# A change to a kernel

A Trainium2 kernel in raw Bass. Each change is traced through the code before it is run; then its result is given, and at the end why.

## The inputs

From the reference program:

~~~python
kernel_name = 'mk_adj_resnorm_d1_adj_128_269211'
_drawn_inputs = setup_inputs
def setup_inputs(seed: int = 0):
    np.random.seed(seed)
    _w = jnp.asarray
    def _rec_inputs():
        import jax
        import jax.numpy as jnp
        _gk = jax.random.key(seed)
        x = -9.806e-05 + 1 * jax.random.normal(jax.random.fold_in(_gk, 1), (8192, 128), jnp.float32)
        _a = jax.random.bernoulli(jax.random.fold_in(_gk, 2), 0.00390625, (8192, 8192))
        _a = jnp.logical_or(_a, jnp.eye(8192, dtype=bool))
        _af = _a.astype(jnp.float32)
        _af = _af * jax.random.uniform(jax.random.fold_in(_gk, 3), (8192, 8192), jnp.float32, 0.05, 1)
        adj = _af
        return x, adj
    x, adj = _rec_inputs()
    def _L0_gnn_setup():
        import jax, jax.numpy as jnp
        import numpy as np
        def _lap_mul(A, x):
            d = 1.0 / jnp.sqrt(jnp.sum(A, axis=-1))
            return d[:, None] * (A @ (d[:, None] * x))
        key = jax.random.key(seed)
        k1, k2, k3, k4, k5, k6 = jax.random.split(key, 6)
        N, D_IN, D_OUT = (4096, 128, 128)
        x = jax.random.normal(k1, (N, D_IN), dtype=jnp.float32)
        A = jax.random.uniform(k2, (N, N), dtype=jnp.float32)
        s1 = 1.0 / np.sqrt(D_IN)
        W1 = jax.random.uniform(k3, (D_IN, D_OUT), minval=-s1, maxval=s1, dtype=jnp.float32)
        b1 = jax.random.uniform(k4, (D_OUT,), minval=-s1, maxval=s1, dtype=jnp.float32)
        W2 = jax.random.uniform(k5, (D_IN, D_OUT), minval=-s1, maxval=s1, dtype=jnp.float32)
        b2 = jax.random.uniform(k6, (D_OUT,), minval=-s1, maxval=s1, dtype=jnp.float32)
        return {'x': x, 'A': A, 'W1': W1, 'b1': b1, 'W2': W2, 'b2': b2, 'sigma': 1, 'k': 4}
    _L0_gnn_all = _L0_gnn_setup()
    _L0_gnn_in = {k: v for k, v in _L0_gnn_all.items() if k in ('W1', 'b1', 'W2', 'b2', )}
    del _L0_gnn_all
    return {
        "x": x,
        "adj": adj,
        "L0_gnn_W1": _L0_gnn_in["W1"],
        "L0_gnn_b1": _L0_gnn_in["b1"],
        "L0_gnn_W2": _L0_gnn_in["W2"],
        "L0_gnn_b2": _L0_gnn_in["b2"],
    }
def setup_inputs(seed=0):
    import zlib
    import numpy as np
    out = dict(_drawn_inputs(seed))
    spreads = {}
    factors = {}
    for name, (base, spread) in spreads.items():
        noise = np.random.default_rng([zlib.crc32(name.encode()), seed]).standard_normal(out[name].shape)
        drawn = base * np.exp(spread * noise) if base else spread * noise
        out[name] = jnp.asarray(drawn.astype(out[name].dtype))
    for name, factor in factors.items():
        out[name] = (out[name] * factor).astype(out[name].dtype)
    return out
~~~

## The kernel

This version passes the check below. Parts that the changes do not touch are left out, as marked.

~~~python
import itertools
import numpy as np
import concourse.bass as bass
from concourse import mybir
from contextlib import ExitStack
F32 = mybir.dt.float32
F32R = mybir.dt.float32r
U32 = mybir.dt.uint32
ALU = mybir.AluOpType
ACT = mybir.ActivationFunctionType
AX = mybir.AxisListType.X
N, D, P = 8192, 128, 128
T = N // P
BC = 512
B = N // BC
TB = BC // P
KNN, TOP = 4, 8
GT = 8
G = T // GT
HB = 9
EC = 2 * BC
NE = N // EC
SQH = B // 2
SLOTS_A, SLOTS_B = 14, 4
SLOTS_2, SLOTS_X = 6, 2
SLOTS_END = (0, 1, 2, 3, SLOTS_2, SLOTS_2 + B // TB)
SLOTS_Y = {16: 2 * B // 4, 17: 3 * B // 4}
X_FROM = {14: 2 * B // 4, 15: 3 * B // 4}
STREAM_END = 12
ORDER_2 = (0, B - 1, B - 2) + tuple(range(1, B - 2))
YB = 7
SUMS_EARLY = 2
STEP_2 = 3
LOW_AT = 10
ROW_BANKS = (2, 0, 3)
DEFER = (0, 1, 2, 3, 4, 4, 4, 3, 1, 0, 0, 0, 0, 0, 0, 0)
AHEAD = 3
RAW_T = 6
BY_POOL = 2
RESTS = 2
LIGHTS, HEAVIES = range(HB), range(HB, B)
LAST = (G - 1) * GT // TB
FIN = (0, 1, 9, 2, 10, 3, 11, 4, 5, 12, 6, 7, 13, 8, 14, 15)
FIN_AT = (22, 28, 34, 41, 48, 55, 62, 69, 76, 83, 90, 97, 103, 109, 115, 123)
OPEN_T, SUM_AFTER, ACC_AT = 6, 4, (9, 20, 40)
SLOT = TB * BC
PT = 2
PIECE = PT * BC
PIECES = GT // PT
PRE = GT // 2
ROWS_X, XH = (10, 11, 12), PRE * 2 // TB
ROWS_0 = (*range(HB), *ROWS_X)
CUTS, BANKS = 7, 2
SEEDED = (3, 4, 5, 6, 7, 2, 1)
SEED_ORDER = (2, 1, 3, 4, 5, 6, 7)
ROUND_AHEAD = 2
PLAIN_TILES = 2
LN_EPS, D2_EPS, SLOPE = 1e-5, 1e-10, 0.1
C_ID, C_WIN = 0, P
WIN = P + 2 * (SQH - 1)
C_E = C_WIN + WIN
C_MASK = C_E + SQH * P
C_ALL = C_MASK + 2
def constants():
    c = np.zeros((P, C_ALL), np.float32)
    c[:, C_ID:C_ID + P] = np.eye(P)
    c[:, C_WIN + 2 * (SQH - 1):C_WIN + 2 * SQH] = -0.5
    for k in range(SQH):
        c[2 * k:2 * k + 2, C_E + k * P:C_E + (k + 1) * P] = 1.0
    c[0::2, C_MASK] = 1.0
    c[1::2, C_MASK + 1] = 1.0
    return c
def held(b):
    return range(b - DEFER[b], b)
def plan_ab():
    loads, products, closed = [], [], {}
    for b in range(B):
        keep = [q for q in range(b + 1, B) if b in held(q)]
        low = list(range(b))
        high = [q for q in range(b + 1, B) if q not in keep]
        order = []
        while low or high:
            more_high = len(high) * (len(order) + 1) > 0 and len(high) >= len(low)
            order.append((high if more_high else low).pop(0))
        order += keep[::-1] + [b]
        loads.append(order)
    for b in range(B):
        on_arrival = [q for q in loads[b] if q < b]
        ahead = sum(q < b - 1 for q in loads[b][:AHEAD + 1])
        late = [] if b == 0 else [(b - 1, b - 1)] + [(r, b - 1) for r in reversed(held(b - 1))]
        products.append([(b, q) for q in on_arrival[:ahead]] + late + [(b, q) for q in on_arrival[ahead:]])
    products.append([(B - 1, B - 1)] + [(r, B - 1) for r in held(B - 1)])
    two = [(b, q) for b in ORDER_2 for q in range(b + 1, B) if b not in held(q)]
    return loads, products, two
def first_h(b):
    return LAST if b in LIGHTS else XH if b in ROWS_X else 0
def plan_tail():
    lights = [(b, h) for b in LIGHTS for h in range(LAST, B)]
    quads = [(HB, h) for h in range(OPEN_T)]
    for h in range(OPEN_T, LAST):
        quads += [lights.pop(0), (HB, h)]
    quads += [(HB, h) for h in range(LAST, B)]
    for b in HEAVIES[1:]:
        for h in range(first_h(b), B):
            if h in (B // 3, 2 * B // 3) and lights:
                quads.append(lights.pop(0))
            quads.append((b, h))
    return quads
def build(nc, x, at, W1, b1, W2, b2, consts, out, xs_dram, xh_dram, xl_dram, acc_dram):
    loads, products, two = plan_ab()
    one = [(b, q) for b in range(B) for q in loads[b]]
    n_one = len(one)
    tail = plan_tail()
    load_at = {bq: n for n, bq in enumerate(one)}
    flat = [bq for part_ in products for bq in part_]
    prod_at = {bq: n + 1 for n, bq in enumerate(flat)}
    closed = {b: max(prod_at[bq] for bq in flat if bq[0] == b) for b in range(B)}
    def left(n):
        b, q = one[n]
        if (b, q) not in prod_at:
            return n + 2
        return n + 3 if q < b else B * (q + 1) + AHEAD + 4
    n_slots = SLOTS_A + SLOTS_X + len(SLOTS_Y)
    slot_of, turn_of, before_of, now = [], [], [], [None] * n_slots
    uses = [0] * n_slots
    def next_slot(n, may):
        def free_at(k):
            if now[k] is None:
                return -1
            if n >= n_one and now[k] < n_one and k in X_FROM:
                return n_one + SLOTS_B + 1
            return left(now[k]) if now[k] < n_one else now[k] + 3
        return min((free_at(k), k) for k in may)[1]
    for n in range(n_one + len(two)):
        if n < n_one - STREAM_END:
            k = next_slot(n, [*range(SLOTS_A), *(k for k, b in SLOTS_Y.items() if left(n) <= B * (b + 1)),
                              *(k for k, b in X_FROM.items() if left(n) <= B * b)])
        elif n < n_one:
            k = next_slot(n, SLOTS_END)
        else:
            k = next_slot(n, [*range(SLOTS_B), *range(SLOTS_A, SLOTS_A + SLOTS_X)])
        slot_of.append(k)
        before_of.append(now[k])
        uses[k] += 1
        turn_of.append(16 * uses[k])
        now[k] = n
    last_in = {}
    for n in range(n_one):
        last_in[slot_of[n]] = n
    ctx = ExitStack()
    with ctx:
        top_of = {"next": -(-nc.sbuf_base // 64) * 64}
        def sb(name, shape, dt=F32, at=None):
            if at is None:
                at = top_of["next"]
                top_of["next"] += -(-int(np.prod(shape[1:])) * 4 // 64) * 64
            top_of[name] = at
            return nc.alloc_sbuf_tensor_at(name, shape, dt, offset=at)
        def sem(name):
            return ctx.enter_context(nc.semaphore(name))
        R1 = sb("R1", [P, 2 * N])
        R2 = sb("R2", [P, N])
        ring = sb("ring", [P, SLOTS_B, TB, BC])
        zh = sb("zh", [P, N], F32R)
        zl = sb("zl", [P, N], F32R)
        sqn = sb("sqn", [P, 2, BC], F32R)
        sel = sb("sel", [P, SQH, P], F32R)
        zst = sb("zst", [P, 2, 2, P], F32R)
        ident = sb("ident", [P, P])
        w1 = sb("w1", [P, D])
        w2 = sb("w2", [P, D])
        b1r = sb("b1r", [P, D])
        b2r = sb("b2r", [P, D])
        masks = sb("masks", [P, 2])
        ones = sb("ones", [P, 1])
        rowsum = sb("rowsum", [P, T])
        dsc = sb("dsc", [P, T])
        sq = sb("sq", [P, T])
        d2s = sb("d2s", [P, T])
        sval_t = sb("sval_t", [P, T * KNN])
        tiny = sb("tiny", [P, 5, GT])
        xs = R1[:, 0:N].rearrange("p (t d) -> p t d", d=D)
        cache = sb("cache", [P, SLOTS_A - SLOTS_2, TB, BC], at=top_of["zh"])
        slots_a = [ring[:, k] for k in range(SLOTS_B)]
        slots_a += [R1[:, N + k * SLOT:N + (k + 1) * SLOT].rearrange("p (k c) -> p k c", c=BC) for k in range(2)]
        slots_a += [cache[:, k] for k in range(SLOTS_A - SLOTS_2)]
        slots_a += [R1[:, k * SLOT:(k + 1) * SLOT].rearrange("p (k c) -> p k c", c=BC) for k in (2, 3)]
        slots_a += [R2[:, b * BC:b * BC + SLOT].rearrange("p (k c) -> p k c", c=BC) for b in SLOTS_Y.values()]
        total = R1[:, N + 2 * SLOT:N + 3 * SLOT]
        tmp = R1[:, 2 * N - SLOT:2 * N]
        half = tmp[:, 0:2 * BC]
        part = tmp[:, 3 * BC:4 * BC]
        e_raw = tmp[:, 0:SQH * P]
        y = tmp[:, 0:BC]
        zn = tmp[:, BC:2 * BC].rearrange("p (j d) -> p j d", j=TB)
        window = tmp[:, 2 * BC:2 * BC + WIN]
        junk = tmp[:, 2 * BC + 256:2 * BC + 256 + P]
        z2 = tmp[:, 3 * BC:4 * BC]
        score = [R1[:, 0:N], R1[:, N:2 * N]]
        cuts = [sb(f"cut{k}", [P, PT, BC], F32R, at=top_of["ring"] + k * PIECE * 4) for k in range(CUTS)]
        raws = [sb(f"raw{k}", [P, PT, BC], at=top_of[f"cut{k}"]) for k in range(CUTS)]
        xgh = sb("xgh", [P, GT, D], F32R, at=top_of["ring"] + CUTS * PIECE * 4)
        nxgh = sb("nxgh", [P, GT, D], F32R)
        row_1 = sb("row_1", [P, 2, BC])
        acc = R2[:, 0:HB * BC]
        sq_row = {c: R2[:, i * EC:(i + 1) * EC].rearrange("p (b c) -> p b c", b=2) for i, c in enumerate(SEEDED[:-2])}
        over_sq = sb("over_sq", [P, 2, 2, BC], at=top_of["sqn"])
        sq_row[2], sq_row[1] = over_sq[:, :, 1], row_1[:, :, :]
        at_ = [max(HB * BC, (len(SEEDED) - 2) * EC)]
        def cut(n):
            at_[0] += n
            return R2[:, at_[0] - n:at_[0]]
        xg = cut(GT * D).rearrange("p (j d) -> p j d", j=GT)
        flush = cut(BC)
        top = cut(GT * TOP).rearrange("p (j m) -> p j m", j=GT)
        place = cut(GT * TOP).bitcast(U32).rearrange("p (j m) -> p j m", j=GT)
        pairs = cut(GT * 2).rearrange("p (j m) -> p j m", j=GT)
        dist = cut(GT * KNN).rearrange("p (j m) -> p j m", j=GT)
        near = cut(GT * KNN).rearrange("p (j m) -> p j m", j=GT)
        sval = sval_t[:, :].rearrange("p (t m) -> p t m", t=T)
        sidx = cut(T * KNN).bitcast(U32).rearrange("p (t m) -> p t m", t=T)
        assert at_[0] + GT * D <= N
        xgl = sb("xgl", [P, GT, D], F32R, at=top_of["R2"] + 4 * at_[0])
        acc_x2 = sb("acc_x2", [P, len(ROWS_X) - 1, BC], at=top_of["xgl"])
        acc_x = [R2[:, HB * BC:(HB + 1) * BC]] + [acc_x2[:, i] for i in range(len(ROWS_X) - 1)]
        xsh = sb("xsh", [P, T, D], F32R, at=top_of["zh"])
        xsl = sb("xsl", [P, T, D], F32R, at=top_of["zl"])
        over1 = top_of["R1"] + 4 * N
        ah_2 = [sb(f"ah_2{k}", [P, TB, BC], F32R, at=over1 + k * SLOT * 4) for k in range(2)]
        al_2 = [sb(f"al_2{k}", [P, TB, BC], F32R, at=top_of["R1"] + k * SLOT * 4) for k in range(2)]
        x_last = sb("x_last", [P, 2, 2, TB, D], F32R, at=over1 + 2 * SLOT * 4)
        def half_of_xs(part, q):
            if q >= B - 2:
                return x_last[:, q - (B - 2), part]
            return (xsh, xsl)[part][:, q * TB:(q + 1) * TB]
        spare = R2[:, (B - 1) * BC:B * BC]
        raw_t = [R1[:, k * SLOT:(k + 1) * SLOT].rearrange("p (k c) -> p k c", c=BC) for k in range(3)]
        for name, where in (("raw_sq", top_of["sqn"]), ("raw_z", top_of["zl"] + 3 * SLOT * 4),
                            ("raw_ring", top_of["ring"] + 3 * SLOT * 4)):
            raw_t.append(sb(name, [P, TB, BC], at=where)[:, :, :])
        def low_tile(t):
            return xsl[:, t] if t < (G - 2) * GT else xsh[:, t + GT]
        ah_t = [sb(f"ah_t{k}", [P, TB, BC], F32R, at=top_of["ring"] + k * SLOT * 4) for k in range(2)]
        al_t = [sb("al_t0", [P, TB, BC], F32R, at=top_of["ring"] + 2 * SLOT * 4),
                sb("al_t1", [P, TB, BC], F32R, at=top_of["R1"] + 3 * SLOT * 4)]
        bt = [N]
        def cut1(n):
            bt[0] += n
            return R1[:, bt[0] - n:bt[0]]
        gx = [cut1(TB * KNN * D).rearrange("p (j m d) -> p j m d", j=TB, m=KNN) for _ in range(2)]
        gs = [cut1(BC).rearrange("p (j d) -> p j d", j=TB) for _ in range(2)]
        yf = [cut1(BC) for _ in range(2)]
        xb = [cut1(BC).rearrange("p (j d) -> p j d", j=TB) for _ in range(2)]
        res = [cut1(BC).rearrange("p (j d) -> p j d", j=TB) for _ in range(2)]
        small = sb("small", [P, 2 * TB * (6 + 2 + 1 + 1)])
        ct = [0]
        def cut2(n):
            ct[0] += n
            return small[:, ct[0] - n:ct[0]]
        stats = [cut2(TB * 6).rearrange("p (j s) -> p j s", j=TB) for _ in range(2)]
        mv = [cut2(TB * 2).rearrange("p (j s) -> p j s", j=TB) for _ in range(2)]
        rstd = [cut2(TB) for _ in range(2)]
        shift = [cut2(TB) for _ in range(2)]
        PS = ctx.enter_context(nc.psum_tensor("PS", [P, 8, BC], F32))
        gate = sem("gate")
        s_const = sem("s_const")
        s_x = [sem(f"s_x{b}") for b in range(B)]
        ld_a = [sem(f"ld_a{s}") for s in range(n_slots)]
        const_ok = sem("const_ok")
        rows_added = sem("rows_added")
        part_ok = sem("part_ok")
        summed = sem("summed")
        prod1 = sem("prod1")
        sums_read = sem("sums_read")
        root_ok = sem("root_ok")
        xs_ok = sem("xs_ok")
        y_saved = sem("y_saved")
        prod2 = sem("prod2")
        xh_ok = sem("xh_ok")
        xl_ok = sem("xl_ok")
        rnd_2 = sem("rnd_2")
        al_ok = sem("al_ok")
        y_ok = sem("y_ok")
        zraw = sem("zraw")
        zn_ok = sem("zn_ok")
        sq_ok = sem("sq_ok")
        zt = sem("zt")
        z2_ok = sem("z2_ok")
        zl_ok = sem("zl_ok")
        sqs = sem("sqs")
        sqn_ok = sem("sqn_ok")
        dve = sem("dve")
# ... lines 293 to 315 left out
        ld_b = [sem(f"ld_b{s}") for s in range(CUTS)]
# ... lines 317 to 322 left out
        rest = [sem(f"rest{s}") for s in range(CUTS)]
# ... lines 324 to 362 left out
        def refine(link, eng, r, y0, a, y1):
# ... lines 364 to 366 left out
            link(eng.tensor_scalar(a, a, -0.5, 1.5, ALU.mult, ALU.add))
# ... lines 368 to 376 left out
        bank_2 = {b: ROW_BANKS[i % len(ROW_BANKS)] for i, b in enumerate(filled)}
        row_of_bank = {b: filled[i - len(ROW_BANKS)] for i, b in enumerate(filled) if i >= len(ROW_BANKS)}
# ... lines 379 to 387 left out
        for n, (b, q) in enumerate(two):
            last_quad[b] = n + 1
        CHAIN = 9
        def is_seeded(first, j, c):
            return c in SEEDED and not (first and j < PLAIN_TILES)
# ... lines 393 to 405 left out
        place_of = {u: n for n, u in enumerate(halved)}
# ... lines 407 to 419 left out
        NP, NP0, LATE, LATE_IN, GAP = HB * PIECES, len(ROWS_0) * PIECES, 10, 18, 7
# ... lines 421 to 461 left out
        def units_before(g):
            return 0 if is_first(g) else HB * g + (2 * len(ROWS_0) - HB)
# ... lines 464 to 467 left out
        def source_of(n):
            g, b, p = place_of_piece(n)
            half = p % (TB // PT) * PT
            return at[b, g * (GT // TB) + p // (TB // PT), :, half:half + PT, :]
# ... lines 472 to 487 left out
        def _(sp):
# ... lines 489 to 496 left out
            for n, (b, q) in enumerate(one + two):
# ... lines 498 to 523 left out
            for n in range(N_PIECES):
                g = group_of[n]
                if n >= CUTS:
                    sp.wait_ge(prodb, n - CUTS + 1)
                sp.dma_start(raws[n % CUTS][:, :, :], source_of(n)).then_inc(ld_b[n % CUTS], 16)
# ... lines 529 to 559 left out
            for u in range(RAW_T, len(tail)):
                for g in range(3, G - 1):
                    if u == tail.index((HB, g * GT // TB)) - 1:
                        load_xs(g)
                for k, at_u in enumerate(ACC_AT):
                    if u == at_u:
                        sp.wait_ge(s_acc, 16 * units_before(G - 1))
                        if k == 0:
                            sp.dma_start(acc_x[0], acc_dram[HB]).then_inc(s_acc_x, 16)
                            sp.dma_start(acc_x2[:, :, :], acc_dram[HB + 1:].rearrange("b p c -> p b c"))\
                              .then_inc(s_acc_x, 16)
                        lights = slice(k * HB // len(ACC_AT), (k + 1) * HB // len(ACC_AT))
# ... lines 572 to 576 left out
        def _(pe):
# ... lines 578 to 634 left out
            for n, (b, q) in enumerate(two):
                first, last = n == last_quad[b] - ends_of[b], n == last_quad[b] - 1
# ... lines 637 to 647 left out
                for k in range(TB):
                    i = pe.matmul(bank, half_of_xs(0, q)[:, k], al_2[n % 2][:, k],
                                  start=False, stop=last and k == TB - 1)
# ... lines 651 to 658 left out
            def scores(g, j, c, first):
# ... lines 660 to 666 left out
                if first and j == PLAIN_TILES and c == 0:
                    pe.wait_ge(sq_row_ok, len(SEEDED))
                if on_seed:
                    pe.wait_ge(seeded, len(SEEDED) * (GT * g + j - PLAIN_TILES) + SEED_ORDER.index(c) + 1)
# ... lines 671 to 689 left out
            def squares_row(i):
                c = SEEDED[i]
                before = [k for k in range(i) if SEEDED[k] % 3 == c % 3]
                if before:
                    pe.wait_ge(sq_row_ok, before[-1] + 1)
                else:
                    pe.wait_ge(copied, PLAIN_TILES * NE)
# ... lines 697 to 700 left out
            def first_half(n):
# ... lines 702 to 708 left out
                for kk in range(PT):
                    t = p * PT + kk
                    pe.matmul(bank, xgh[:, t], cuts[n % CUTS][:, kk], start=opens(n) and kk == 0, stop=False,
                              skip_group_check=True)
                    i = pe.matmul(bank, xgl[:, t], cuts[n % CUTS][:, kk], start=False, stop=False,
                                  skip_group_check=True)
                i.then_inc(ah_read, 1)
            def second_half(n):
# ... lines 717 to 719 left out
                pe.wait_ge(rest[n % CUTS], 16 * (n // CUTS + 1))
                for kk in range(PT):
                    i = pe.matmul(PS[:, 4 + unit(n) % BANKS], nxgh[:, p * PT + kk], cuts[n % CUTS][:, kk],
                                  start=False, stop=closes(n) and kk == PT - 1, skip_group_check=True)
                i.then_inc(prodb, 1)
            def group_pe(g):
                for j in range(GT):
                    for c in range(NE):
# ... lines 728 to 737 left out
                        if is_first(g) and (j, c) == (PLAIN_TILES - 1, NE - 1):
                            for i in range(len(SEEDED)):
# ... lines 740 to 750 left out
            def quad(u):
                b, h = tail[u]
                light = b in LIGHTS
                bank = PS[:, 2 + b % 2] if light else PS[:, (b - HB) % 2]
                first, last = h == first_h(b), h == B - 1
# ... lines 756 to 760 left out
                elif first and not light and b >= HB + 2:
                    pe.wait_ge(yf_heavy, b - HB - 1)
                if plain[u]:
                    pe.wait_ge(xg_ok, chain_of(G - 1, False))
                    pe.wait_ge(ld_t[u % RAW_T], 16 * (u // RAW_T + 1))
                    for k in range(TB):
                        i = pe.matmul(bank, xg[:, (h * TB + k) % GT], raw_t[u % RAW_T][:, k],
                                      start=from_zero and k == 0, stop=last and k == TB - 1,
# ... lines 769 to 785 left out
            def gathered(f):
                light = FIN[f] in LIGHTS
                bank = PS[:, 4 + f % 2] if light else PS[:, (FIN[f] - HB) % 2]
# ... lines 789 to 812 left out
        def _(act):
# ... lines 814 to 828 left out
            for b in range(B):
                if b == B - 1:
                    for q in halves[:-2]:
                        high_half(q)
                act.wait_ge(sums_read, b + 1)
                act.activation(tiny[:, 0, 0:TB], rowsum[:, b * TB:(b + 1) * TB], ACT.Sqrt).then_inc(root_ok, 1)
                if b == B - 1:
                    round_2(0)
                    for q in halves[-2:]:
                        high_half(q)
                    round_2(1)
                while saved < B and all(q <= b for r, q in flat if r == saved):
                    act.wait_ge(prod1, closed[saved])
                    for k, first in SLOTS_Y.items():
                        if first == saved:
                            free_of_stage_1(act, k)
                    act.activation(R2[:, saved * BC:(saved + 1) * BC], PS[:, saved % YB], ACT.Copy)\
                       .then_inc(y_saved, 1)
                    saved += 1
                if b < B - 1:
                    act.wait_ge(xs_ok, b + 1)
            def z_squares(pi):
                b = blocks2[pi]
                act.wait_ge(zn_ok, pi + 1)
                for j in range(TB):
                    if pi + j:
                        act.wait_ge(sq_ok, TB * pi + j)
                    act.activation(junk, zn[:, j], ACT.Square,
                                   accum_out=sq[:, b * TB + j:b * TB + j + 1]).then_inc(sq_ok, 1)
            def z_split(pi):
                b = blocks2[pi]
                act.wait_ge(zt, pi + 1)
                act.activation(zh[:, b * BC:(b + 1) * BC], PS[:, 5], ACT.Copy)
                if pi >= 1:
                    act.wait_ge(sqs, pi)
                act.activation(z2, PS[:, 5], ACT.Square).then_inc(z2_ok, 1)
            for n in range(2, len(two)):
                round_2(n)
                for pi in range(B):
                    if n == made[pi] + 5:
                        z_split(pi)
                    if n == made[pi] + 4:
                        z_squares(pi)
            z_squares(B - 3)
            z_split(B - 3)
            z_squares(B - 2)
            def s_of_distances(g, early_part=False):
                lo, hi = part_of(g, early_part)
                act.wait_ge(dist_ok, chain_of(g, early_part))
                act.activation(dist[:, lo:hi], dist[:, lo:hi], ACT.Sqrt).then_inc(act3, 1)
                act.wait_ge(act3, chain_of(g, early_part))
                act.activation(near[:, lo:hi], dist[:, lo:hi], ACT.Exp, scale=-0.5).then_inc(near_ok, 1)
            def root_of_sums(g, early_part=False):
                lo, hi = part_of(g, early_part)
                act.wait_ge(r2_ok, chain_of(g, early_part))
                act.activation(tiny[:, 1, lo:hi], tiny[:, 0, lo:hi], ACT.Sqrt).then_inc(root2_ok, 1)
            def flush_unit(w):
                act.wait_ge(prodb, last_of[w] + 1)
                if w:
                    act.wait_ge(s_acc, 16 * w)
                act.activation(flush, PS[:, 4 + w % BANKS], ACT.Copy, scale=-1.0).then_inc(flushed, 1)
            def copy_squares(i):
                act.wait_ge(y_ok, B)
                act.wait_ge(sq_rows, i + 1)
                act.activation(sq_row[SEEDED[i]], pair(False, 0, SEEDED[i]), ACT.Copy).then_inc(sq_row_ok, 1)
            def seed(c):
                act.activation(pair(False, 0, c), sq_row[c], ACT.Copy).then_inc(seeded, 1)
            def group_act(g):
                first = isinstance(g, int) and g == 0
                for j in range(GT):
                    for c in range(NE):
                        if c == 0 and not (first and j < 2):
                            act.wait_ge(placed, GT * g + j - 1)
                        if c == 0 and first and j == 0:
                            act.wait_ge(prod2, len(two))
                            act.wait_ge(xl_ok, len(halves))
                        if c == 0 and first and j == 1:
                            act.wait_ge(sqs, B)
                        act.wait_ge(gram, NE * (GT * g + j) + c + 1)
                        act.activation(score[j % 2][:, c * EC:(c + 1) * EC].rearrange("p (b c) -> p b c", b=2),
                                       pair(first, j, c), ACT.Copy).then_inc(copied, 1)
                        if first and (j, c) == (PLAIN_TILES - 1, NE - 1):
                            for i in range(len(SEEDED)):
                                copy_squares(i)
                            act.wait_ge(sq_row_ok, len(SEEDED))
                            for k in SEED_ORDER[:2]:
                                seed(k)
                        if first and (j, c) == (0, 0):
                            z_split(B - 2)
                            z_squares(B - 1)
                        if first and (j, c) == (0, 1):
                            z_split(B - 1)
                        if not first and (j, c) == (1, 3):
                            s_of_distances(g - 1)
                        if not first and (j, c) == (1, 6):
                            root_of_sums(g - 1)
                        if first and (j, c) == (PRE + 1, 3):
                            s_of_distances(g, True)
                        if first and (j, c) == (PRE + 1, 6):
                            root_of_sums(g, True)
                        if c + 3 in SEEDED and not (first and j < PLAIN_TILES):
                            act.wait_ge(copied, NE * (GT * g + j) + c + 1)
                            seed(c + 3)
                        last = is_last(g) and j == GT - 1
                        if (c - 5 in (0, 2)) and not (first and j < PLAIN_TILES) and not last:
                            act.wait_ge(copied, NE * (GT * g + j) + c + 1)
                            seed(2 if c == 5 else 1)
                        for w in flush_at[(g * GT + j) * NE + c]:
                            flush_unit(w)
            for g in range(G):
                group_act(g)
            for w in flush_at[CHUNKS]:
                flush_unit(w)
            act.wait_ge(prodb, N_PIECES)
            def round_t(u):
                act.wait_ge(ld_t[u % RAW_T], 16 * (u // RAW_T + 1))
                wait_halves_free(act, u)
                act.activation(ah_t[place_of[u] % 2][:, :, :], raw_t[u % RAW_T], ACT.Copy).then_inc(rnd_t, 1)
            def load_xb(f):
                if f >= 2:
                    act.wait_ge(out_ok, f - 1)
                act.dma_start(xb[f % 2], x[:, FIN[f] * TB:(FIN[f] + 1) * TB]).then_inc(s_xb[f % 2], 16)
            def weigh(f, j):
                act.wait_ge(s_gx[f % 2][j], 16 * KNN * (f // 2 + 1))
                t = FIN[f] * TB + j
                for m in range(KNN):
                    i = act.activation(gx[f % 2][:, j, m], gx[f % 2][:, j, m], ACT.Copy, scale=sval[:, t, m:m + 1])
                i.then_inc(wt_ok, 1)
            def heavy_y(f):
                act.wait_ge(u_ok, f + 1)
                if f >= 2:
                    act.wait_ge(v_ok, f - 1)
                act.activation(yf[f % 2], PS[:, (FIN[f] - HB) % 2], ACT.Copy).then_inc(yf_heavy, 1)
            def root_var(f):
                act.wait_ge(var_ok, f + 1)
                act.activation(rstd[f % 2], mv[f % 2][:, :, 1], ACT.Sqrt).then_inc(std_ok, 1)
            def normalize(f):
                act.wait_ge(shift_ok, f + 1)
                if f >= 2:
                    act.wait_ge(s_out[f % 2], 16 * (f // 2))
                for j in range(TB):
                    i = act.activation(res[f % 2][:, j], xb[f % 2][:, j], ACT.Identity,
                                       bias=shift[f % 2][:, j:j + 1], scale=rstd[f % 2][:, j:j + 1])
                i.then_inc(out_ok, 1)
            def store(f):
                act.wait_ge(out_ok, f + 1)
                act.dma_start(out[:, FIN[f] * TB:(FIN[f] + 1) * TB], res[f % 2]).then_inc(s_out[f % 2], 16)
            def seed_heavy(i):
                act.wait_ge(s_acc_x, 32)
                if ROWS_X[i] - 2 in HEAVIES:
                    act.wait_ge(yf_heavy, n_heavy[FIN.index(ROWS_X[i] - 2)])
                act.activation(PS[:, (ROWS_X[i] - HB) % 2], acc_x[i], ACT.Copy).then_inc(acc_seeded, 1)
            for u in range(len(tail)):
                if not plain[u]:
                    round_t(u)
                for i, b in enumerate(ROWS_X):
                    if u == (FIN_AT[FIN.index(b - 2)] + 2 if b - 2 in HEAVIES else FIN_AT[0] - 8):
                        seed_heavy(i)
                if u == BY_POOL:
                    s_of_distances(G - 1)
                if u == BY_POOL + 1:
                    root_of_sums(G - 1)
                    act.wait_ge(placed, T)
                for f in range(B):
                    if u == FIN_AT[f] - 3:
                        load_xb(f)
                    if 0 <= u - FIN_AT[f] + 7 < TB:
                        weigh(f, u - FIN_AT[f] + 7)
                    if u == FIN_AT[f] + 1 and FIN[f] in HEAVIES:
                        heavy_y(f)
                    if u == FIN_AT[f] + 6:
                        root_var(f)
                    if u == FIN_AT[f] + 8:
                        normalize(f)
                        store(f)
            heavy_y(B - 1)
            root_var(B - 1)
            normalize(B - 1)
            store(B - 1)
            for k in range(2):
                act.wait_ge(s_out[k], 16 * B // 2)
        @block.gpsimd
        def _(pool):
            def stationary(g, j, first):
                if not (first and j < 2):
                    pool.wait_ge(gram, NE * (GT * g + j - 1))
                    hold(pool)
                t = (GT * g + j) * P
                pool.tensor_copy(zst[:, j % 2, 0], zh[:, bass.ds(t, P)]).then_inc(st_ok, 1)
                pool.tensor_copy(zst[:, j % 2, 1], zl[:, bass.ds(t, P)]).then_inc(st_ok, 1)
            def add_unit(w):
                pool.wait_ge(flushed, w + 1)
                if w < len(ROWS_0):
                    pool.dma_start(acc_dram[w], flush).then_inc(s_acc, 16)
                else:
                    _, b, _ = place_of_piece(last_of[w])
                    row = ROWS_0.index(b)
                    pool.dma_start(acc_dram[row], flush, accum_op=ALU.add).then_inc(s_acc, 16)
            def minus_rounded(n):
                pool.wait_ge(ld_b[n % CUTS], 16 * (n // CUTS + 1))
                pool.tensor_scalar(cuts[n % CUTS][:, :, :], raws[n % CUTS][:, :, :], -1.0, None, ALU.mult)\
                    .then_inc(rounded, 1)
            def add_piece(n):
                pool.wait_ge(ah_read, n + 1)
                pool.dma_start(cuts[n % CUTS][:, :, :], source_of(n), accum_op=ALU.add)\
                    .then_inc(rest[n % CUTS], 16)
            def take_first(g):
                if not is_first(g):
                    pool.wait_ge(near_ok, chain_of(g - 1, False))
                    hold(pool)
                pool.wait_ge(placed, GT * g + 1)
                hold(pool)
                pool.tensor_scalar(dist[:, 0:1], top[:, 0:1, 0:KNN], -2.0, None, ALU.mult)
                pool.tensor_copy(sidx[:, bass.ds(g * GT, 1)], place[:, 0:1, 0:KNN]).then_inc(taken, 1)
            def take_others(g, early_part=False):
                lo, hi = part_of(g, early_part)
                start = max(lo, 1)
                tiles = slice(lo, hi) if is_first(g) else bass.ds(g * GT, GT)
                others = slice(start, hi) if is_first(g) else bass.ds(g * GT + 1, GT - 1)
                lk = Link(pool, pool3, CHAIN * (chain_of(g, early_part) - 1))
                pool.wait_ge(taken, g + 1)
                hold(pool)
                pool.wait_ge(placed, GT * g + hi)
                hold(pool)
                lk(pool.tensor_scalar(dist[:, start:hi], top[:, start:hi, 0:KNN], -2.0, None, ALU.mult))
                hold(pool)
                lk(pool.tensor_tensor(dist[:, lo:hi], dist[:, lo:hi], bcast(sq[:, tiles], KNN), ALU.add))
                hold(pool)
                pool.tensor_scalar(dist[:, lo:hi], dist[:, lo:hi], 0.0, D2_EPS, ALU.max, ALU.add).then_inc(dist_ok, 1)
                i = pool.tensor_copy(sidx[:, others], place[:, start:hi, 0:KNN])
                if not early_part:
                    i.then_inc(idx_ok, 1)
            def near_sums(g, early_part=False):
                lo, hi = part_of(g, early_part)
                lk = Link(pool, pool3, CHAIN * (chain_of(g, early_part) - 1) + 2)
                tiles = tiles_of(g, early_part)
                pool.wait_ge(near_ok, chain_of(g, early_part))
                hold(pool)
                lk(pool.tensor_tensor(pairs[:, lo:hi], near[:, lo:hi, 0:2], near[:, lo:hi, 2:4], ALU.add))
                hold(pool)
                lk(pool.tensor_tensor(tiny[:, 2, lo:hi], pairs[:, lo:hi, 0], pairs[:, lo:hi, 1], ALU.add))
                hold(pool)
                pool.tensor_tensor(tiny[:, 0, lo:hi], tiny[:, 2, lo:hi], rowsum[:, tiles], ALU.add).then_inc(r2_ok, 1)
                pool.tensor_copy(sval[:, tiles], near[:, lo:hi])
                pool.wait_ge(r2_ok, chain_of(g, early_part))
                hold(pool)
            def scale_of_rows(g, early_part=False):
                lo, hi = part_of(g, early_part)
                lk = Link(pool, pool3, CHAIN * (chain_of(g, early_part) - 1) + 4)
                pool.wait_ge(recip_ok, chain_of(g, early_part))
                hold(pool)
                refine(lk, pool, tiny[:, 0, lo:hi], tiny[:, 3, lo:hi], tiny[:, 2, lo:hi], tiny[:, 4, lo:hi])
                hold(pool)
                lk(pool.tensor_copy(d2s[:, tiles_of(g, early_part)], tiny[:, 4, lo:hi]))
                assert 4 + lk.n == CHAIN
                pool.sem_inc(d2_ok, 1)
            def scale_xg(g, early_part=False):
                lo, hi = part_of(g, early_part)
                pool.wait_ge(s_xn, 16 * (g + 1))
                hold(pool)
                pool.wait_ge(d2_ok, chain_of(g, early_part))
                hold(pool)
                pool.tensor_tensor(xg[:, lo:hi], xg[:, lo:hi], bcast(tiny[:, 4, lo:hi], D), ALU.mult)\
                    .then_inc(xg_scaled, 1)
            def high_of_xg(g, early_part=False):
                lo, hi = part_of(g, early_part)
                if not is_first(g):
                    pool.wait_ge(ah_read, pieces_before(g))
                    hold(pool)
                    pool.wait_ge(s_split, 32 * g)
                    hold(pool)
                pool.wait_ge(xg_scaled, chain_of(g, early_part))
                hold(pool)
                pool.tensor_copy(xgh[:, lo:hi, :], xg[:, lo:hi]).then_inc(xgh_ok, 1)
            def low_of_xg(g, early_part=False):
                lo, hi = part_of(g, early_part)
                pool.wait_ge(xgh_ok, chain_of(g, early_part))
                pool.tensor_tensor(xgl[:, lo:hi, :], xg[:, lo:hi], xgh[:, lo:hi, :].bitcast(F32), ALU.subtract)\
                    .then_inc(xg_ok, 1)
            def minus_high_of_xg(g, early_part=False):
                lo, hi = part_of(g, early_part)
                if not is_first(g):
                    pool.wait_ge(prodb, pieces_before(g))
                pool.wait_ge(xgh_ok, chain_of(g, early_part))
                pool.tensor_scalar(nxgh[:, lo:hi, :], xgh[:, lo:hi, :].bitcast(F32), -1.0, None, ALU.mult)\
                    .then_inc(nxgh_ok, 1)
            def group_pool(g):
                first = isinstance(g, int) and g == 0
# ... lines 1117 to 1186 left out
        def _(v):
# ... lines 1188 to 1193 left out
            def add_quad(b, i):
# ... lines 1195 to 1201 left out
                v.tensor_tensor(total.rearrange("p (k c) -> p k c", c=BC), other, slots_a[slot_of[n]], ALU.add)\
                 .then_inc(rows_added, 1)
            def add_tiles(b):
                v.wait_ge(rows_added, (B - 1) * (b + 1))
                link(v.tensor_tensor(half, total[:, 0:2 * BC], total[:, 2 * BC:4 * BC], ALU.add))
                v.tensor_tensor(part, half[:, 0:BC], half[:, BC:2 * BC], ALU.add).then_inc(part_ok, 1)
# ... lines 1208 to 1223 left out
            for b in range(B):
                for i in range(1, B):
# ... lines 1226 to 1230 left out
                    if b == B - 1:
                        for k, q in enumerate(halves[:-2]):
# ... lines 1233 to 1239 left out
            def make_y(pi):
# ... lines 1241 to 1244 left out
                cols = R2[:, b * BC:(b + 1) * BC]
                if b == B - 1:
                    v.tensor_copy(y, cols).then_inc(y_ok, 1)
                else:
                    v.wait_ge(prod2, last_quad[b])
                    v.tensor_tensor(y, cols, PS[:, bank_2[b]], ALU.add).then_inc(y_ok, 1)
            def make_z(pi):
# ... lines 1252 to 1256 left out
                for j in range(TB):
                    t = b * TB + j
                    i = v.scalar_tensor_tensor(zn[:, j], PS[:, 4, j * P:(j + 1) * P], dsc[:, t:t + 1], b1r[:, :],
                                               ALU.mult, ALU.add)
# ... lines 1261 to 1275 left out
            def squares_split(h, step):
# ... lines 1277 to 1283 left out
                if step == 3:
                    link(v.scalar_tensor_tensor(sqn[:, h], sqn[:, h].bitcast(F32), masks[:, 0:1], spare,
                                                ALU.mult, ALU.add))
# ... lines 1287 to 1327 left out
            def last_chain_a(lk):
# ... lines 1329 to 1332 left out
                lk(v.tensor_tensor(dist, dist, bcast(sq[:, g * GT:T], KNN), ALU.add))
                v.tensor_scalar(dist, dist, 0.0, D2_EPS, ALU.max, ALU.add).then_inc(dist_ok, 1)
                v.tensor_copy(sidx[:, g * GT:T], place[:, :, 0:KNN]).then_inc(idx_ok, 1)
            def last_near_sums(lk):
                g = G - 1
                v.wait_ge(near_ok, chain_of(g, False))
                lk(v.tensor_reduce(tiny[:, 2], near, AX, ALU.add))
                v.tensor_tensor(tiny[:, 0], tiny[:, 2], rowsum[:, g * GT:T], ALU.add).then_inc(r2_ok, 1)
# ... lines 1341 to 1364 left out
            def light_sum(b):
                v.wait_ge(prod_t, tail.index((b, B - 1)) + 1)
                v.wait_ge(s_acc_in[b * len(ACC_AT) // HB], 16)
                cols = acc[:, b * BC:(b + 1) * BC]
                v.tensor_tensor(cols, cols, PS[:, 2 + b % 2], ALU.add).then_inc(light_ok, 1)
            def neighbours(f, j):
                v.wait_ge(wt_ok, TB * f + j + 1)
                lt(v.tensor_tensor(gx[f % 2][:, j, 0:2], gx[f % 2][:, j, 0:2], gx[f % 2][:, j, 2:4], ALU.add))
                if f >= 2:
                    v.wait_ge(u_ok, f - 1)
                v.tensor_tensor(gs[f % 2][:, j], gx[f % 2][:, j, 0], gx[f % 2][:, j, 1], ALU.add).then_inc(gs_ok, 1)
            def light_y(f):
# ... lines 1377 to 1380 left out
                v.tensor_tensor(yf[f % 2], PS[:, 4 + f % 2], acc[:, FIN[f] * BC:(FIN[f] + 1) * BC], ALU.add)\
                 .then_inc(yf_light, 1)
            def add_bias(f):
                v.wait_ge(s_xb[f % 2], 16 * (f // 2 + 1))
                lt(v.tensor_tensor(xb[f % 2], xb[f % 2], b2r[:, :].unsqueeze(1).to_broadcast([P, TB, D]), ALU.add))
            def residual(f):
                v.wait_ge(v_ok, f + 1)
                for j in range(TB):
                    t = FIN[f] * TB + j
                    i = v.scalar_tensor_tensor(xb[f % 2][:, j], PS[:, 6 + f % 2, j * P:(j + 1) * P], d2s[:, t:t + 1],
                                               xb[f % 2][:, j], ALU.mult, ALU.add)
                lt(i)
            def moments(f):
# ... lines 1394 to 1399 left out
                v.tensor_scalar(mv[f % 2][:, :, 1], mv[f % 2][:, :, 1], LN_EPS, None, ALU.add).then_inc(var_ok, 1)
# ... lines 1401 to 1455 left out
~~~

## The check

Each version is built for the chip and then run in the instruction-level simulator with its race detector on. The run must end, and the outputs must be finite and agree with the reference within bounds. A version can fail by a data race, a semaphore race, a deadlock, NaN or inf, wrong values, a read of memory that it has not written, or a refusal by the build. The simulator fills memory that was never written with NaN and refuses most reads of bytes that still belong to an earlier tile. The race detector takes semaphore waits and drains, with what follows from them, as order. Queue order serves between TensorE's matmuls and transposes, except in the row-tile case below; on another engine it does not order a compute instruction's write after an earlier compute instruction's read, whatever the distance. It also counts as data races, when nothing orders them, two engines on one PSUM bank and 32-partition quadrant, reads included; two matmuls from different row tiles of one tiling mode into one bank and quadrant; and two Pool instructions in which different Q7 cores both read or both write the same 16 partitions, the cores being counted from each operand's start partition. A wait on an engine's compute instruction covers its earlier compute instructions. Most reads of SBUF or PSUM bytes last written under another tensor's name are refused, padding included.

## Change 1, to the kernel above

~~~diff
--- before.py
+++ after.py
@@ -1030,7 +1030,7 @@
                     .then_inc(rounded, 1)
             def add_piece(n):
                 pool.wait_ge(ah_read, n + 1)
-                pool.dma_start(cuts[n % CUTS][:, :, :], source_of(n), accum_op=ALU.add)\
+                pool.dma_start(raws[n % CUTS][:, :, :], source_of(n), accum_op=ALU.add)\
                     .then_inc(rest[n % CUTS], 16)
             def take_first(g):
                 if not is_first(g):
~~~

### Trace

1. The diff has one hunk, in `add_piece(n)`. The destination of the accumulating Pool DMA changes from `cuts[n % CUTS]` (F32R) to `raws[n % CUTS]` (F32). Source `source_of(n)`, `accum_op=ALU.add`, the wait on `ah_read` and the increment of `rest[n % CUTS]` by 16 are untouched.

2. Address and shape. `cuts[k]` is `sb(f"cut{k}", [P, PT, BC], F32R, at=top_of["ring"] + k * PIECE * 4)`, and `raws[k]` is `sb(f"raw{k}", [P, PT, BC], at=top_of[f"cut{k}"])`. With PIECE = 2 * 512 = 1024 elements, slot k starts 4096 k bytes past the ring's base. Both tensors take 4096 bytes per partition and coincide exactly. The new destination is in bounds, with the same [128, 2, 512] shape as before, so no neighbour is touched. The two allocations still carry different names, `raw0` and `cut0` for slot 0. No space is added.

3. Legality of the DMA. It is issued from Pool. The Trainium skill's page "DMA: Bandwidth & Descriptors" allows accumulate only on the software path from GpSimd, and cast there too. An F32 destination drops the cast to float32r and keeps the accumulate on a legal queue. Could the builder object that the matmul's F32R operand lacks a rounding writer? `minus_rounded` still writes `cuts` as F32R, so each cut tensor keeps one such writer. Whether a check would look past the name to the overlapping raw tensor is not shown; this stays a smaller risk.

4. Order for n = 0. SP issues `sp.dma_start(raws[n % CUTS]..., source_of(n)).then_inc(ld_b[n % CUTS], 16)`. Pool waits for `ld_b[0]` at 16, and `minus_rounded(0)` reads raw0 and writes cut0, then increments `rounded`. `first_half(0)` multiplies `cuts[0]` by `xgh` and `xgl`, and its last matmul increments `ah_read` to 1. `add_piece(0)` waits for `ah_read` at 1, and so follows both matmul reads. `second_half(0)` waits for `rest[0]` at 16, the full DMA count. Bytes and semaphores are those of before, so no new unordered pair appears.

5. Later trips. For n = 7, slot 0 again, SP waits `prodb` at 1 before reloading, and the second half of piece 0 has then been read; `rest[0]` must reach 16 * (7 // 7 + 1) = 32. A middle piece n = 100 uses slot 2 and asks 16 * (14 + 1) = 240. The last piece, `N_PIECES - 1`, follows the same formula. Every piece still gives one increment of 16, so there is no deadlock and no semaphore race. That closes on the unchanged `.then_inc(rest[n % CUTS], 16)`.

6. Who owns the bytes when they are read? After SP's load the owner of slot 0 is `raw0`, and the read in `minus_rounded(0)` is under `raw0`, which is consistent. Its write makes `cut0` the owner, and `first_half(0)` reads `cut0`, also consistent. Next comes the changed DMA. The Trainium skill's DMA page says an accumulate reads its destination and writes it later. So `add_piece(0)` reads all 4096 bytes per partition under `raw0`, although they were last written under `cut0`. The check refuses most reads of bytes last written under another tensor's name.

7. Could that destination read be left unexamined, as part of a write? Then the DMA makes `raw0` the owner of the slot. `second_half(0)` executes `pe.matmul(PS[:, 4 + unit(n) % BANKS], nxgh[:, p * PT + kk], cuts[n % CUTS][:, kk], ...)`, which reads `cut0`. No write under `cut0` lies between the DMA and this matmul: `rest[0]` is raised by the DMA itself. This read meets the same refusal. Both ways the fault arises at piece 0, on every schedule.

8. Numerically the bytes would hold minus the rounded value plus the source, which is the wanted remainder without its rounding to float32r. No NaN arises and any value change would be small, but no output is reached after the refusal.

9. Ranking. The certain fault is the name change across an aliased slot: first the accumulate's read of `raw0` over bytes owned by `cut0`, and failing that the matmul's read of `cut0` over bytes owned by `raw0`. A build objection about unrounded float32r input is possible but rests on unseen behaviour. Races and hangs close on the unchanged waits. The forecast is a refused read of another tensor's data, in the first streamed piece.

Verdict before the run: it reads memory that it has not written, or goes out of bounds (chance of passing: 5 in 100).

### Result

The version read memory that it had not written, or went out of bounds.

~~~text
RuntimeError: Attempt to read data for sbuf tensor raw0_78 (id: 35) accessed memory that's potentially conflicting with
  - cut0_71 (line 158, 
~~~

## Trying a fix

Step 6 of the trace found this fault. The `raw0_78` (id 35) of the message is the accumulate's own destination, and `cut0_71` (line 158) is the name `minus_rounded` last wrote. The repair keeps each slot under `raws` throughout.

~~~diff
--- before.py
+++ after.py
@@ -709,7 +709,7 @@
                 for kk in range(PT):
                     t = p * PT + kk
-                    pe.matmul(bank, xgh[:, t], cuts[n % CUTS][:, kk], start=opens(n) and kk == 0, stop=False,
+                    pe.matmul(bank, xgh[:, t].bitcast(F32), raws[n % CUTS][:, kk], start=opens(n) and kk == 0, stop=False,
                               skip_group_check=True)
-                    i = pe.matmul(bank, xgl[:, t], cuts[n % CUTS][:, kk], start=False, stop=False,
+                    i = pe.matmul(bank, xgl[:, t].bitcast(F32), raws[n % CUTS][:, kk], start=False, stop=False,
                                   skip_group_check=True)
                 i.then_inc(ah_read, 1)
@@ -720,5 +720,5 @@
                 pe.wait_ge(rest[n % CUTS], 16 * (n // CUTS + 1))
                 for kk in range(PT):
-                    i = pe.matmul(PS[:, 4 + unit(n) % BANKS], nxgh[:, p * PT + kk], cuts[n % CUTS][:, kk],
+                    i = pe.matmul(PS[:, 4 + unit(n) % BANKS], nxgh[:, p * PT + kk].bitcast(F32), raws[n % CUTS][:, kk],
                                   start=False, stop=closes(n) and kk == PT - 1, skip_group_check=True)
                 i.then_inc(prodb, 1)
@@ -1027,5 +1027,5 @@
             def minus_rounded(n):
                 pool.wait_ge(ld_b[n % CUTS], 16 * (n // CUTS + 1))
-                pool.tensor_scalar(cuts[n % CUTS][:, :, :], raws[n % CUTS][:, :, :], -1.0, None, ALU.mult)\
+                pool.tensor_scalar(raws[n % CUTS][:, :, :].bitcast(F32R), raws[n % CUTS][:, :, :], -1.0, None, ALU.mult)\
                     .then_inc(rounded, 1)
             def add_piece(n):
~~~

Load, rounding, both halves and the accumulate now use the one name, so neither refusal remains. `minus_rounded` still rounds through an F32R view. The matmuls take F32 on both sides, so no unrounded F32R operand appears. Bytes, waits and counts stay. The risks are an unseen reader of `cuts` in left-out lines and a builder objection to a view; the values should be at least as close as before. Chance of passing: 80 in 100.

The patched version passed the check.

The run confirms that one name per slot, with F32 operands in both halves, passes; the patched version was not run on a chip. The patch cures the fault and keeps the F32 accumulate, at the price of the F32R products on the streamed pieces. No wait was added, and no single hunk was tested alone. The forecast's closer values were not measured, and its unseen reader of `cuts` is a guess at left-out lines.

## Why change 1 failed

The deciding rule is the check's, on bytes last written under another tensor's name. It reaches this DMA because an accumulate reads its destination. Before the change, rounding, accumulate and both halves all used `cuts`, and only the load and the read that rounds it used `raws`. The refusal itself is the checker's: addresses, byte counts and waits are those of the passing kernel. Whether an unrounded remainder read as float32r would matter on a chip was not run.

The trace in hindsight. The forecast was right, and step 6 decided it. The result settles step 7's doubt, since the destination read is examined. It also settles the build objection of steps 3 and 9, since the failing version was built and reached the simulator's read. Step 8's "any value change would be small" was not tested, because the patched version reads the unrounded remainder with F32 matmuls, not F32R ones.

To carry over. When a change swaps one alias of an SBUF slot for another in an accumulating DMA, treat the destination as a read as well, and check under which name those bytes were last written and will next be read.
